# A change to a kernel

A Trainium2 kernel in raw Bass. Each change is traced through the code before it is run; then its result is given, and at the end why.

## The inputs

The reference program's inputs, by name, type and shape:

~~~text
L0_attn_x: float32 [16, 512, 128]
L0_attn_Wq: float32 [128, 128]
L0_attn_Wk: float32 [32, 128]
L0_attn_Wv: float32 [32, 128]
L0_attn_Wo: float32 [128, 128]
L0_attn_q_gain: float32 [16]
L0_attn_pair_mix: float32 [8, 2, 2]
L0_ffn_router_w: float32 [8, 128]
L0_ffn_w_gate: float32 [8, 256, 128]
L0_ffn_w_up: float32 [8, 256, 128]
L0_ffn_w_down: float32 [8, 128, 256]
~~~

## The kernel

This version passes the check below. Parts that the changes do not touch are left out, as marked.

~~~python
from contextlib import ExitStack
import concourse.bass as bass
import numpy as np
from concourse import mybir
F32 = mybir.dt.float32
F32R = mybir.dt.float32r
BF16 = mybir.dt.bfloat16
I32 = mybir.dt.int32
U32 = mybir.dt.uint32
ALU = mybir.AluOpType
ACT = mybir.ActivationFunctionType
AX = mybir.AxisListType
P = 128
SEQS, SEQ = 16, 512
DIM, HEADS, KV, HD = 128, 16, 4, 8
J = HEADS // KV
WIN = 32
CH = P // WIN
TPS = SEQ // P
NT = SEQS * TPS
TOK = SEQS * SEQ
QF, KF = HEADS * HD, KV * HD
RF = QF + KF
HF = RF // 2
PF = 3 * HF + KF
TX = 3 * P
# ... lines 27 to 49 stand in the diff
    t = tile(s, lag)
    return t // TPS if t is not None and t % TPS == TPS - 1 else None
def upto(s, lag):
    return min(max(s - lag + 1, 0), NT)
def batches(s):
# ... lines 55 to 60 stand in the diff
    eng.sem_inc(passed, 1)
def wait(eng, sem, value):
    if value > 0:
        eng.wait_ge(sem, value)
def run(eng, chain):
    count = [0]
    def link(ins):
        count[0] += 1
        ins.then_inc(chain, 1)
        eng.wait_ge(chain, count[0])
    return link
def kernel_body(nc, x, w_proj, rope, gain, wo_self, wo_pair, mix_self, mix_pair, w_router,
                w_gu, w_dn, ident_in, oneblk_in, eyes_in, masks_in, selg_in, tri_in, region_in, cells_in, out):
    xs_dram = nc.dram_tensor("expert_in", (BASE * P, DIM), F32, kind="Internal").ap()
    ys_dram = nc.dram_tensor("expert_out", (NB * P, DIM), F32, kind="Internal").ap()
# ... lines 76 to 79 left out
    with ExitStack() as ctx:
        def sb(name, shape, dt=F32):
            return ctx.enter_context(nc.sbuf_tensor(name, shape, dt))
        def sem(name):
            return ctx.enter_context(nc.semaphore(name))
# ... lines 85 to 93 left out
        ident = sb("ident", [P, P])
# ... lines 95 to 98 left out
        region = sb("region", [P, EXP])
        cells = sb("cells", [P, 2 * CELLS + 2 + EXP + 2 * NB])
        zero = sb("zero", [P, DIM])
# ... lines 102 to 124 left out
        both = sb("both", [P, 2, TPS + 1, EXP], BF16)
        rk, prod = sb("rk", [P, TPS, EXP]), sb("prod", [P, 2, TPS, EXP])
        slot_r = sb("slot_r", [P, 4, TPS * 2], U32)
# ... lines 128 to 143 stand in the diff
        xb, xbT = sb("xb", [P, U, DIM]), sb("xbT", [P, 4, P])
        sil, h, hT = sb("sil", [P, 2, FF]), sb("h", [P, 4, FF]), sb("hT", [P, 4, FF])
        yb = sb("yb", [P, U, DIM])
        ga = sb("ga", [P, 8, 2, DIM])
        acc, oo = sb("acc", [P, 2, DIM]), sb("oo", [P, 4, DIM])
        chb = ctx.enter_context(nc.psum_tensor("chb", [P, CH, 512], F32))
# ... lines 150 to 156 stand in the diff
        rt_chain, tb_chain = sem("rt_chain"), sem("tb_chain")
        rec_ok, acc_ok = sem("rec_ok"), sem("acc_ok")
        ln1_stats, rstd1, nb1_ok, act_ln = sem("ln1_stats"), sem("rstd1"), sem("nb1_ok"), sem("act_ln")
        ln2_stats, rstd2, nb2_ok = sem("ln2_stats"), sem("rstd2"), sem("nb2_ok")
        xh_ok, batch_done, xyT_ok, proj_done = sem("xh_ok"), sem("batch_done"), sem("xyT_ok"), sem("proj_done")
        v_ok, t12_ok, ss_ok, rms_ok = sem("v_ok"), sem("t12_ok"), sem("ss_ok"), sem("rms_ok")
        t3_ok, t4_ok, tr_ok = sem("t3_ok"), sem("t4_ok"), sem("tr_ok")
        kp_in = [sem(f"kprev_in{n}") for n in range(8)]
        scores_done, max_ok, tm_done, stm_ok = sem("scores_done"), sem("max_ok"), sem("tm_done"), sem("stm_ok")
        exp_ok, pv_done, nd_ok, y_ok = sem("exp_ok"), sem("pv_done"), sem("nd_ok"), sem("y_ok")
        wo_done, x2_ok, xn2_ok, lg_done = sem("wo_done"), sem("x2_ok"), sem("xn2_ok"), sem("lg_done")
        lg_read, dd_ok, ee_ok, both_ok = sem("lg_read"), sem("dd_ok"), sem("ee_ok"), sem("both_ok")
        rank_done, rank_read, slot_ok = sem("rank_done"), sem("rank_read"), sem("slot_ok")
        scat = [sem(f"scattered{n}") for n in range(4)]
        cols_ok, colsT_done, tabs_ok, tail_ok, tail_in = (sem(n) for n in (
            "cols_ok", "colsT_done", "tabs_ok", "tail_ok", "tail_in"))
        xb_in = [sem(f"xb_in{n}") for n in range(U)]
        yb_out = [sem(f"yb_out{n}") for n in range(4)]
        bt_done, xbT_ok, gu_done, sil_ok, h_ok = (sem(n) for n in ("bt_done", "xbT_ok", "gu_done", "sil_ok", "h_ok"))
        ht_done, hT_ok, dn_done, yb_ok = sem("ht_done"), sem("hT_ok"), sem("dn_done"), sem("yb_ok")
# ... lines 177 to 183 stand in the diff
                     (region, region_in), (cells, cells_in))
        CONSTS = len(constants) * 16
# ... lines 186 to 189 left out
        def _(sp):
# ... lines 191 to 193 left out
            def step(s):
                q = group(s, 1)
                if q is not None and q + 4 < SEQS:
                    sp.wait_ge(ln1_stats, (TPS + 1) * (q + 1))
                    load_x(q + 4)
                q = group(s, L_XT + 1)
                if q is not None:
                    sp.wait_ge(v_ok, (q + 1) * TPS)
                    sp.dma_start(v_dram[q * SEQ:(q + 1) * SEQ, :].rearrange("(t p) f -> p t f", p=P),
                                 vtok[:, q % 2 * TPS:(q % 2 + 1) * TPS, :]).then_inc(v_saved, 16)
                t = tile(s, L_TR)
                if t is not None:
                    r = t % 8
                    sp.wait_ge(tr_ok, t + 1)
                    sp.dma_start(qk[WIN:P, r, 2 * P:3 * P], qk[0:P - WIN, r, P:2 * P]).then_inc(kp_in[r], 16)
                    if t % TPS:
                        sp.dma_start(qk[0:WIN, r, 2 * P:3 * P], qk[P - WIN:P, r - 1, P:2 * P]).then_inc(kp_in[r], 16)
                q = group(s, L_XT + 2)
                if q is not None:
                    sp.wait_ge(v_saved, (q + 1) * 16)
                    wait(sp, pv_done, (q - 1) * TPS)
                    src = v_dram[q * SEQ:(q + 1) * SEQ, :].rearrange("(t c k) f -> k t c f", c=CH, k=WIN)
                    for g in range(KV):
                        sp.dma_start(vext[g * WIN:(g + 1) * WIN, q % 2 * TPS:(q % 2 + 1) * TPS, :,
                                          g * HD:(g + 1) * HD],
                                     src[:, :, :, g * HD:(g + 1) * HD]).then_inc(v_in, 16)
            for q in range(4):
                load_x(q)
            sp.wait_ge(zero_ok, 1)
            for n in range(SPARE):
# ... lines 224 to 241 stand in the diff
                        at = pair[0] & BASE - 1
                    else:
                        at = (pair[0] >> BASE.bit_length() - 1) & BASE - 1
                    wait(sp, bt_done, b - U + 1)
                    sp.dma_start(xb[:, b % U, :], xs_rows[bass.ds(at, 1), :, :].rearrange("o p d -> (o p) d"))\
                      .then_inc(xb_in[b % U], 16)
                b = block_at(s, B_STORE)
                if b is not None and b % 2:
                    k = b % U - 1
                    sp.wait_ge(yb_ok, b + 1)
                    sp.dma_start(ys_dram[(b - 1) * P:(b + 1) * P, :].rearrange("(n p) d -> p n d", p=P),
                                 yb[:, k:k + 2, :]).then_inc(yb_out[k // 2], 16)
            def store_out(k):
                sp.wait_ge(comb_ok, k + 2)
                par = k % 4 // 2
# ... lines 257 to 262 stand in the diff
                if u == 6 and i >= 0 and s < NB:
                    store_out(i * TPS)
            for k in range((NB // U - C_FIRST) * TPS, NT, 2):
                store_out(k)
            for n in range(2):
                sp.wait_ge(stored[n], NT // 4 * 16)
        @block.scalar
        def _(act):
# ... lines 271 to 284 left out
            def step(s):
# ... lines 286 to 342 left out
                q = group(s, L_RT + 3)
                if q is not None:
                    act.wait_ge(dd_ok, q + 1)
# ... lines 346 to 352 stand in the diff
                if b is not None:
                    act.wait_ge(gu_done, b + 1)
# ... lines 355 to 357 left out
                if b is not None:
                    act.wait_ge(ht_done, b + 1)
                    wait(act, dn_done, b - 3)
                    nc.scalar.copy(hT[:, b % 4, :], chb[:, 2 + b % 2, 0:FF]).then_inc(hT_ok, 1)
                b = block_at(s, B_BT)
# ... lines 363 to 371 stand in the diff
            pe.wait_ge(c_attn, CONSTS)
            pe.wait_ge(c_mem, MEM)
            def transposes(s):
                tx, ty, t2 = tile(s, L_XT), tile(s, L_TY), tile(s, L_TX2)
                last = None
                if batches(s) > batches(s - 1):
                    wait(pe, xyT_ok, batches(s - 1))
                    wait(pe, stm_ok, upto(s - 1, L_MAX))
                if tx is not None:
                    pe.wait_ge(xh_ok, tx + 1)
                    last = nc.tensor.transpose(tp[:, 0:P], xh[:, tx % 4, :], ident[:, :])
                if ty is not None:
                    pe.wait_ge(y_ok, ty + 1)
                    last = nc.tensor.transpose(tp[:, P:2 * P], y[:, ty % 2, :], ident[:, :])
                if t2 is not None:
                    pe.wait_ge(xn2_ok, t2 + 1)
                    last = nc.tensor.transpose(tp[:, 2 * P:TX], xn2[:, t2 % 16, :], ident[:, :])
                if last is not None:
                    last.then_inc(batch_done, 1)
# ... lines 391 to 422 left out
            def attend(s):
# ... lines 424 to 445 left out
                if b is not None:
# ... lines 447 to 450 left out
                    for half in range(2):
                        for c in range(CH):
                            last = nc.tensor.matmul(chb[:, c, (2 + half) * P:(3 + half) * P],
                                                    qk[rows[c], b % 8, (1 + half) * P:(2 + half) * P],
                                                    qk[rows[c], b % 8, 0:P],
                                                    start=False, stop=(half == 1), skip_group_check=True)
                last.then_inc(scores_done, 1)
            def step(s):
                transposes(s)
                t = tile(s, L_PV)
                if t is not None:
                    weigh_values(t)
                if batches(s) > batches(s - 1):
                    pe.wait_ge(xyT_ok, batches(s))
                t = tile(s, L_XT)
                if t is not None:
                    wait(pe, t12_ok, t)
                    nc.tensor.matmul(pp[:, 0:PF], xyT[:, s % 2, 0:P], wp[:, :], start=True, stop=True)\
                      .then_inc(proj_done, 1)
                wait(pe, x2_ok, upto(s - 1, L_TY))
                wait(pe, lg_read, upto(s - 1, L_RT) // TPS)
                wait(pe, rank_read, upto(s - 1, L_RANK) // TPS)
                t = tile(s, L_RT)
                if t is not None:
                    v = t % TPS
                    nc.tensor.matmul(pm[:, LG + v * EXP:LG + (v + 1) * EXP], xyT[:, s % 2, 2 * P:TX], wr[:, :],
                                     start=True, stop=True).then_inc(lg_done, 1)
                q = group(s, L_RANK)
                if q is not None:
                    rank(q)
                t = tile(s, L_TY)
                if t is not None:
                    nc.tensor.matmul(pm[:, 0:DIM], xyT[:, s % 2, P:2 * P], wo[:, :], start=True, stop=True)\
                      .then_inc(wo_done, 1)
                t = tile(s, L_MAX)
                if t is not None:
                    pe.wait_ge(max_ok, 2 * t + 2)
                    nc.tensor.transpose(tp[:, TX:TX + P], mx[:, t % 4, :, :].rearrange("p c n -> p (c n)"),
# ... lines 489 to 501 stand in the diff
                return word[b // U] >> b % U * (EXP - 1).bit_length() & EXP - 1
            def slot(s):
                b = block_at(s, B_GU)
                if b is not None:
                    e = expert(b)
                    pe.wait_ge(xbT_ok, b + 1)
# ... lines 508 to 513 stand in the diff
                if b is not None:
                    pe.wait_ge(h_ok, b + 1)
                    wait(pe, hT_ok, b - 1)
                    for k in range(2):
                        last = nc.tensor.transpose(chb[:, 2 + b % 2, k * P:(k + 1) * P],
                                                   h[:, b % 4, k * P:(k + 1) * P], ident[:, :])
                    last.then_inc(ht_done, 1)
                b = block_at(s, B_BT)
# ... lines 522 to 528 stand in the diff
                    pe.wait_ge(hT_ok, b + 1)
                    wait(pe, yb_ok, b - 1)
                    for k in range(2):
                        last = nc.tensor.matmul(dn_ps[b % 2][:, 0:DIM], hT[:, b % 4, k * P:(k + 1) * P],
# ... lines 533 to 542 stand in the diff
            dve.wait_ge(c_attn, CONSTS)
            for u in range(TPS):
                for n in range(2):
                    q_part = tab[:, u, n, :].rearrange("p (a x) -> p a x", a=2)[:, :, 0:QF // 2]
                    nc.vector.tensor_tensor(q_part, q_part, gn[:, :, :], ALU.mult)
            nc.vector.tensor_copy(base[:, 0, :], region[:, :]).then_inc(c_mem, 1)
            nc.vector.tensor_scalar(wor[:, :], wop[:, :], mixp[:, 0:1], None, ALU.mult).then_inc(wor_ok, 1)
            dve.wait_ge(wor_ok, 1)
            nc.vector.scalar_tensor_tensor(out=wo[:, :], in0=wos[:, :], scalar=mixs[:, 0:1], in1=wor[:, :],
                                           op0=ALU.mult, op1=ALU.add).then_inc(c_mem, 1)
            first_slot = cells[:, 0:CELLS]
# ... lines 554 to 560 stand in the diff
            def chosen(q, n):
                dve.wait_ge(rt_chain, q * RT_OPS + n)
            def copy_logits(q):
                dve.wait_ge(lg_done, (q + 1) * TPS)
                wait(dve, rt_chain, q * RT_OPS)
# ... lines 566 to 620 left out
            def kept_sums(q):
                chosen(q, 14)
                nc.vector.tensor_reduce(sums[:, :, :], keep[:, :, :, :], AX.X, ALU.add).then_inc(rt_chain, 1)
            def weights(q):
                chosen(q, 16)
                nc.vector.reciprocal(w12[:, q * TPS:(q + 1) * TPS, :].rearrange("p v k -> p k v"), sums[:, :, :])\
                  .then_inc(rt_chain, 1)
# ... lines 628 to 636 stand in the diff
                nc.vector.tensor_tensor(prod[:, :, :, :], oh[:, q % 2, :, :, :],
                                        rk[:, :, :].unsqueeze(1).to_broadcast([P, 2, TPS, EXP]), ALU.mult)\
                  .then_inc(rt_chain, 1)
            def slots(q):
                chosen(q, 15)
                nc.vector.tensor_reduce(slot_all[:, q, :].rearrange("p (v k) -> p k v", k=2), prod[:, :, :, :],
                                        AX.X, ALU.add).then_inc(rt_chain, 1)
# ... lines 644 to 662 left out
            def step(s):
# ... lines 664 to 782 left out
                if t is not None:
                    wait(dve, ln2_stats, t // TPS * (TPS + 1))
                    dve.wait_ge(x2_ok, t + 1)
                    apart(dve, passed)
# ... lines 787 to 856 stand in the diff
                    dve.wait_ge(sil_ok, b + 1)
                    wait(dve, ht_done, b - 3)
                    nc.vector.tensor_tensor(h[:, b % 4, :], sil[:, b % 2, :], chb[:, b % 2, FF:2 * FF],
                                            ALU.mult).then_inc(h_ok, 1)
# ... lines 861 to 865 left out
            def combine(k):
                m, r = k // 8, k % 8
                dve.wait_ge(gath[r], (m + 1) * 32)
                wait(dve, comb_ok, k - 1)
                nc.vector.scalar_tensor_tensor(out=acc[:, r % 2, :], in0=ga[:, r, 0, :], scalar=w12[:, k, 0:1],
                                               in1=xa[:, k, :], op0=ALU.mult, op1=ALU.add).then_inc(acc_ok, 1)
                dve.wait_ge(acc_ok, k + 1)
                wait(dve, stored[r % 4 // 2], (m * 2 + r // 4) * 16)
                nc.vector.scalar_tensor_tensor(out=oo[:, r % 4, :], in0=ga[:, r, 1, :], scalar=w12[:, k, 1:2],
# ... lines 875 to 881 stand in the diff
            for k in range(done, NT):
                combine(k)
        @block.gpsimd
        def _(pool):
            nc.gpsimd.memset(vext[:, :, :, :], 0.0).then_inc(c_mem, 1)
            nc.gpsimd.memset(qk[0:WIN, :, 2 * P:3 * P], 0.0).then_inc(c_mem, 1)
            def scatter(t, k):
                q, v = t // TPS, t % TPS
                nc.gpsimd.indirect_dma_start(
                    xs_dram, bass.IndirectOffsetOnAxis(ap=slot_r[:, q % 4, 2 * v + k:2 * v + k + 1], axis=0),
                    xn2[:, t % 16, :], None).then_inc(scat[q % 4], 16)
            def step(s):
                out_t = tile(s, L_SCAT)
                t = tile(s, L_RMS)
                if t is not None:
# ... lines 897 to 902 stand in the diff
                    scatter(out_t, 0)
                if t is not None:
                    pool.wait_ge(t3_ok, t + 1)
                    pool.wait_ge(rms_ok, t + 1)
                    wait(pool, tr_ok, t - 3)
                    src = t3[:, r, :].rearrange("p (a h d) -> p a h d", a=2, d=HD // 2)
                    nc.gpsimd.tensor_tensor(
                        tq[:, r, 0:QF].rearrange("p (h a d) -> p a h d", a=2, d=HD // 2), src[:, :, 0:HEADS, :],
                        rr[:, r, 0:HEADS].unsqueeze(1).unsqueeze(3).to_broadcast([P, 2, HEADS, HD // 2]), ALU.mult)
                    nc.gpsimd.tensor_tensor(
                        tq[:, r, QF:].rearrange("p (g z) -> p g z", g=KV)[:, :, 0:HD]
                        .rearrange("p g (a d) -> p a g d", a=2), src[:, :, HEADS:, :],
                        rr[:, r, HEADS:].unsqueeze(1).unsqueeze(3).to_broadcast([P, 2, KV, HD // 2]), ALU.mult)\
                      .then_inc(t4_ok, 1)
                if out_t is not None:
                    scatter(out_t, 1)
# ... lines 919 to 948 stand in the diff
    qrow = np.array([h * HD + d for h in heads for d in range(HD)])
    half = [np.array([h * HD + n * HD // 2 + d for h in heads for d in range(HD // 2)]) for n in range(2)]
    khalf = [np.array([g * HD + n * HD // 2 + d for g in range(KV) for d in range(HD // 2)]) for n in range(2)]
    partner = np.array([(h ^ 1) * HD + d for h in heads for d in range(HD)])
# ... lines 953 to 955 left out
    low, high = (np.concatenate([wq[half[n]], wk[khalf[n]]]) for n in range(2))
# ... lines 957 to 968 left out
def _constants():
# ... lines 970 to 977 left out
    own = np.arange(KF) // HD
    q, k = np.arange(WIN)[:, None], np.arange(WIN)[None, :]
    cur, old, none = np.where(k <= q, 0, NEG), np.where(k > q, 0, NEG), np.full((WIN, WIN), NEG)
    forms = []
    for prev_s, prev_t in ((old, old.T), (none, old.T), (old, none)):
        forms.append(np.concatenate([np.tile(m, (1, 4)) for m in (cur, prev_s, cur.T, prev_t)], 1))
    selg = np.zeros((CH, WIN, KV, WIN))
    for g in range(KV):
        selg[:, g, g] = 1
# ... lines 987 to 993 stand in the diff
    return {
        "rope": rope.reshape(TPS, P, 2, RF).transpose(1, 0, 2, 3),
        "ident_in": np.eye(P, dtype=f),
        "oneblk_in": np.repeat(np.repeat(np.eye(KV), WIN, 0), HD, 1).astype(f),
        "eyes_in": np.tile(np.eye(WIN), (CH, 4)).astype(bfloat16),
        "masks_in": np.tile(np.stack(forms, 1), (CH, 1, 1)).astype(bfloat16),
# ... lines 1000 to 1019 left out
~~~

## The check

Each version is built for the chip and then run in the instruction-level simulator with its race detector on. The run must end, and the outputs must be finite and agree with the reference within bounds. A version can fail by a data race, a semaphore race, a deadlock, NaN or inf, wrong values, a read of memory that it has not written, or a refusal by the build. The simulator fills memory that was never written with NaN and refuses most reads of bytes that still belong to an earlier tile. The race detector takes semaphore waits and drains, with what follows from them, as order. Queue order serves between TensorE's matmuls and transposes, except in the row-tile case below; on another engine it does not order a compute instruction's write after an earlier compute instruction's read, whatever the distance. It also counts as data races, when nothing orders them, two engines on one PSUM bank and 32-partition quadrant, reads included; two matmuls from different row tiles of one tiling mode into one bank and quadrant; and two Pool instructions in which different Q7 cores both read or both write the same 16 partitions, the cores being counted from each operand's start partition. A wait on an engine's compute instruction covers its earlier compute instructions. Most reads of SBUF or PSUM bytes last written under another tensor's name are refused, padding included.

## Change 1, to the kernel above

~~~diff
--- before.py
+++ after.py
@@ -27,23 +27,31 @@
 EXP, FF = 8, 256
 CAP = TOK + P
 SLACK = EXP * (P - 1) // P
-NB = 2 * NT + SLACK + 1
+SPLIT = 12
+PARTS = ((0, SPLIT), (SPLIT, SEQS))
+NBS = tuple(2 * TPS * (q1 - q0) + SLACK + 1 for q0, q1 in PARTS)
+NBA, NB = NBS[0], sum(NBS)
 JITTER = 2.0 * 0.01
 RT_OPS = 18
 SPARE = 8
 ROWS = EXP * CAP + SPARE * P
 BASE = 1024
 CELLS = SEQS * EXP
+MOST = SPLIT * EXP
+PAD = 64
 U = 8
 RMS_EPS, LN_EPS = 1e-6, 1e-5
 NEG = -1.7e38
-assert NB % U == 0 and KF == WIN and QF == P
+assert NBA % U == 0 and NB % U == 0 and NBA <= P and MOST <= 2 * PAD and KF == WIN and QF == P
 (L_XH, L_XT, L_RMS, L_TR, L_S, L_MAX, L_ST, L_EXP, L_PV) = (5, 6, 7, 8, 9, 10, 11, 12, 13)
 (L_TY, L_XN2, L_TX2, L_RT, L_RANK, L_SCAT) = (14, 19, 20, 20, 23, 27)
 STEPS = NT + L_SCAT
 (B_LOAD, B_BT, B_GU, B_HT, B_DN, B_STORE) = (0, 3, 5, 6, 7, 8)
-C_FIRST = 4
+C_FIRST = 5
 MEM = 8
+S_MOE = NT + L_PV
+QUICK = 6
+T_STEP, T_SLOT, T_COLS = 71, 22, 44
 def tile(s, lag):
     return s - lag if 0 <= s - lag < NT else None
 def group(s, lag):
@@ -55,6 +63,9 @@
     return min(max(s - L_XT + 1, 0), NT + L_TX2 - L_XT)
 def scores(s):
     return min(max(s - L_S + 1, 0), NT + L_ST - L_S)
+def drain_at(i):
+    k = i if i <= QUICK else QUICK + (i - QUICK) // 2 if (i - QUICK) % 2 == 0 else None
+    return S_MOE + k if k is not None and S_MOE + k < STEPS else None
 def block_at(s, lag):
     return s - lag if 0 <= s - lag < NB else None
 def apart(eng, passed):
@@ -128,16 +139,16 @@
         slot_all = sb("slot_all", [P, SEQS, TPS * 2])
         w12 = sb("w12", [P, NT, 2])
         base = sb("base", [P, SEQS + 1, EXP])
-        cnt, cnt_i, cb = sb("cnt", [P, CELLS]), sb("cnt_i", [P, CELLS], I32), sb("cb", [P, CELLS])
-        start, nblk = sb("start", [P, CELLS]), sb("nblk", [P, CELLS])
-        cum, low = ([sb(f"{name}{n}", [P, CELLS]) for n in range(2)] for name in ("cum", "low"))
+        cnt, cnt_i, cb = sb("cnt", [P, EXP + MOST]), sb("cnt_i", [P, MOST], I32), sb("cb", [P, EXP + CELLS])
+        scan = sb("scan", [P, 5, PAD + MOST])
+        aligned, begin = sb("aligned", [P, EXP]), sb("begin", [P, MOST])
         limits, shifts = sb("limits", [P, SEQS, 2 * EXP]), sb("shifts", [P, SEQS, 2 * EXP])
         jumps = sb("jumps", [P, SEQS, 2 * EXP])
         past = sb("past", [P, SEQS, 2 * TPS, 2 * EXP])
         row_all = sb("row_all", [P, NT, 2], U32)
-        off, delta = sb("off", [P, CELLS + 1]), sb("delta", [P, CELLS])
-        ind, cols = sb("ind", [P, 4, CELLS]), sb("cols", [P, 4])
-        tabs, tail = sb("tabs", [1, NB // 2], I32), sb("tail", [1, EXP], I32)
+        off, delta = sb("off", [P, MOST + 1]), sb("delta", [P, MOST])
+        ind, cols = sb("ind", [P, 2, MOST]), sb("cols", [P, 2])
+        tabs, tail = sb("tabs", [1, NB // 2], I32), sb("tail", [1, 2, EXP], I32)
         pairs, pair_sum = sb("pairs", [1, NB // 2, 2]), sb("pair_sum", [1, NB // 2])
         digits, packed = sb("digits", [1, NB // U, U]), sb("packed", [1, NB // U], I32)
         summed = sb("summed", [1, NB // U])
@@ -150,7 +161,9 @@
         pp, pv, tp, pm = (ctx.enter_context(nc.psum_tensor(n, [P, 512], F32))
                           for n in ("pp", "pv", "tp", "pm"))
         LG, PREF, TOT = P, P + TPS * EXP, P + 2 * TPS * EXP
+        COLS, BT = 2 * P, 2 * P
         c_attn, c_moe, c_mem, c_zero = (sem(n) for n in ("const_attn", "const_moe", "const_mem", "const_zero"))
+        pads_ok, aligned_ok = sem("pads_ok"), sem("aligned_ok")
         passed, zero_ok, wor_ok = sem("passed"), sem("zero_ok"), sem("wor_ok")
         x_in = [sem(f"x_in{n}") for n in range(4)]
         v_saved, v_in = sem("v_saved"), sem("v_in")
@@ -177,7 +190,7 @@
         limits_ok, row_chain, comb_ok = sem("limits_ok"), sem("row_chain"), sem("comb_ok")
         gath = [sem(f"gathered{n}") for n in range(2 * TPS)]
         stored = [sem(f"stored{n}") for n in range(2)]
-        bt_ps, dn_ps = (tp, pm), (pp, pv)
+        bt_ps, dn_ps = (pp, pv), (pp, pv)
         constants = ((ident, ident_in), (wp, w_proj), (tab, rope), (gn, gain), (wos, wo_self),
                      (wop, wo_pair), (mixs, mix_self), (mixp, mix_pair), (wr, w_router),
                      (oneblk, oneblk_in), (eyes, eyes_in), (masks, masks_in), (selg, selg_in), (tri, tri_in),
@@ -224,18 +237,24 @@
                 sp.dma_start(xs_dram[EXP * CAP + n * P:EXP * CAP + (n + 1) * P, :], zero[:, :]).then_inc(c_zero, 16)
             for s in range(STEPS):
                 step(s)
+            def clear_tail(part, e):
+                at = sp.value_load(tail[0:1, part, e:e + 1], min_val=0, max_val=EXP * CAP)
+                sp.dma_start(xs_dram[bass.ds(at, P), :], zero[:, :]).then_inc(tail_in, 16)
+            def dispatched(part):
+                sp.wait_ge(tail_in, (part + 1) * EXP * 16)
+                for n in range(4):
+                    sp.wait_ge(scat[n], PARTS[part][1] // 4 * TPS * 2 * 16)
+                sp.wait_ge(tabs_ok, part + 1)
             sp.wait_ge(tail_ok, 1)
             for e in range(EXP):
-                at = sp.value_load(tail[0:1, e:e + 1], min_val=0, max_val=EXP * CAP)
-                sp.dma_start(xs_dram[bass.ds(at, P), :], zero[:, :]).then_inc(tail_in, 16)
-            sp.wait_ge(tail_in, EXP * 16)
+                clear_tail(0, e)
             sp.wait_ge(c_zero, SPARE * 16)
-            for n in range(4):
-                sp.wait_ge(scat[n], NT // 4 * 2 * 16)
-            sp.wait_ge(tabs_ok, 1)
+            dispatched(0)
             pair = [None]
             def slot(s):
                 b = block_at(s, B_LOAD)
+                if b == NBA:
+                    dispatched(1)
                 if b is not None:
                     if b % 2 == 0:
                         pair[0] = sp.value_load(tabs[0:1, b // 2:b // 2 + 1], min_val=0, max_val=BASE * BASE - 1)
@@ -257,6 +276,10 @@
                 sp.dma_start(out_v[:, k:k + 2, :], oo[:, 2 * par:2 * par + 2, :]).then_inc(stored[par], 16)
             for s in range(NB + B_STORE):
                 slot(s)
+                if s == T_COLS - EXP:
+                    sp.wait_ge(tail_ok, 2)
+                if T_COLS - EXP <= s < T_COLS:
+                    clear_tail(1, s - (T_COLS - EXP))
                 i, u = s // U - C_FIRST, s % U
                 if u == 2 and i >= 1:
                     store_out((i - 1) * TPS + 2)
@@ -346,7 +369,7 @@
                     nc.scalar.activation(ee[:, :, :, :], dd[:, :, :, :], ACT.Exp).then_inc(ee_ok, 1)
             act.wait_ge(c_attn, CONSTS)
             nc.scalar.copy(selr[:, :], selg[:, :]).then_inc(c_mem, 1)
-            for s in range(STEPS):
+            for s in range(S_MOE):
                 step(s)
             def slot(s):
                 b = block_at(s, B_GU)
@@ -363,9 +386,16 @@
                 if b is not None:
                     act.wait_ge(bt_done, b + 1)
                     wait(act, gu_done, b - 3)
-                    nc.scalar.copy(xbT[:, b % 4, :], bt_ps[b % 2][:, 0:P]).then_inc(xbT_ok, 1)
-            act.preload_act_table_set("silu_and_others")
+                    nc.scalar.copy(xbT[:, b % 4, :], bt_ps[b % 2][:, BT:BT + P]).then_inc(xbT_ok, 1)
             for s in range(NB + B_STORE):
+                d = drain_at(s)
+                if d is not None:
+                    last = group(d, L_RT + 3) == SEQS - 1
+                    if last:
+                        act.preload_act_table_set("natural_log_exp_and_others")
+                    step(d)
+                    if last or s == B_GU:
+                        act.preload_act_table_set("silu_and_others")
                 slot(s)
         @block.tensor
         def _(pe):
@@ -489,13 +519,19 @@
                                         ident[:, :]).then_inc(tm_done, 1)
                 if scores(s) > scores(s - 1):
                     attend(s)
-            for s in range(STEPS):
+            def turn_columns(part):
+                pe.wait_ge(cols_ok, part + 1)
+                for n in range(2):
+                    last = nc.tensor.transpose(pm[0:1, COLS + n * P:COLS + (n + 1) * P], cols[:, n:n + 1],
+                                               ident[:, :])
+                last.then_inc(colsT_done, 1)
+            for s in range(S_MOE):
+                if s == S_MOE - 1:
+                    turn_columns(0)
                 step(s)
-            pe.wait_ge(cols_ok, 1)
-            for n in range(4):
-                last = nc.tensor.transpose(pm[0:1, n * P:(n + 1) * P], cols[:, n:n + 1], ident[:, :])
-            last.then_inc(colsT_done, 1)
-            pe.wait_ge(tabs_ok, 1)
+            pe.wait_ge(nd_ok, NT)
+            pe.wait_ge(v_ok, NT)
+            pe.wait_ge(t12_ok, NT)
             pe.wait_ge(c_moe, 32)
             word = {}
             def expert(b):
@@ -508,6 +544,10 @@
                     wait(pe, h_ok, b - 1)
                     nc.tensor.matmul(chb[:, b % 2, :], xbT[:, b % 4, :], wgu[:, e, :],
                                      start=True, stop=True).then_inc(gu_done, 1)
+                if s == NBA:
+                    pe.wait_ge(tabs_ok, 2)
+                if s == 3:
+                    pe.wait_ge(tabs_ok, 1)
                 if s % U == 3 and s < NB:
                     word[s // U] = pe.value_load(packed[0:1, s // U:s // U + 1], min_val=0, max_val=EXP ** U - 1)
                 b = block_at(s, B_HT)
@@ -522,7 +562,7 @@
                 if b is not None:
                     pe.wait_ge(xb_in[b % U], (b // U + 1) * 16)
                     wait(pe, xbT_ok, b - 1)
-                    nc.tensor.transpose(bt_ps[b % 2][:, 0:P], xb[:, b % U, :], ident[:, :]).then_inc(bt_done, 1)
+                    nc.tensor.transpose(bt_ps[b % 2][:, BT:BT + P], xb[:, b % U, :], ident[:, :]).then_inc(bt_done, 1)
                 b = block_at(s, B_DN)
                 if b is not None:
                     e = expert(b)
@@ -533,10 +573,18 @@
                                                 wdn[:, e, k, :], start=(k == 0), stop=(k == 1))
                     last.then_inc(dn_done, 1)
             for s in range(NB + B_STORE):
+                d = drain_at(s)
+                if d is not None:
+                    step(d)
+                if s == T_COLS:
+                    turn_columns(1)
                 slot(s)
         @block.vector
         def _(dve):
             nc.vector.memset(zero[:, :], 0.0).then_inc(zero_ok, 1)
+            nc.vector.memset(scan[:, :, 0:PAD], 0.0).then_inc(pads_ok, 1)
+            nc.vector.memset(cnt[:, 0:EXP], 0.0).then_inc(pads_ok, 1)
+            nc.vector.memset(cb[:, 0:EXP], 0.0).then_inc(pads_ok, 1)
             nc.vector.memset(tq[:, :, :], 0.0).then_inc(c_mem, 1)
             nc.vector.memset(mx[:, :, :, :], 0.0).then_inc(c_mem, 1)
             nc.vector.memset(both[:, :, :, :], 0.0).then_inc(c_mem, 1)
@@ -554,7 +602,7 @@
             step_expert = cells[:, CELLS:2 * CELLS]
             block_no = cells[:, 2 * CELLS:2 * CELLS + 2]
             powers = cells[0:1, 2 * CELLS + 2 + EXP:2 * CELLS + 2 + EXP + NB]
-            pair_base = cells[0:1, 2 * CELLS + 2 + EXP + NB:]
+            pair_base = cells[0:1, 2 * CELLS + 2 + EXP + NB:2 * CELLS + 2 + EXP + 2 * NB]
             order = cells[:, 2 * CELLS + 2:2 * CELLS + 2 + EXP].unsqueeze(1).to_broadcast([P, TPS, EXP])
             def over_experts(a):
                 return a.unsqueeze(2).to_broadcast([P, TPS, EXP])
@@ -628,9 +676,13 @@
             def ranks(q):
                 dve.wait_ge(rank_done, q + 1)
                 wait(dve, rank_read, q)
-                nc.vector.tensor_tensor(base[:, q + 1, :], base[:, q, :], pm[:, TOT:TOT + EXP], ALU.add)
+                before = base[:, q, :]
+                if q == SPLIT:
+                    dve.wait_ge(aligned_ok, 1)
+                    before = aligned[:, :]
+                nc.vector.tensor_tensor(base[:, q + 1, :], before, pm[:, TOT:TOT + EXP], ALU.add)
                 nc.vector.tensor_tensor(rk[:, :, :], pm[:, PREF:TOT].rearrange("p (v e) -> p v e", v=TPS),
-                                        base[:, q, :].unsqueeze(1).to_broadcast([P, TPS, EXP]), ALU.add)\
+                                        before.unsqueeze(1).to_broadcast([P, TPS, EXP]), ALU.add)\
                   .then_inc(rank_read, 1)
             def own_ranks(q):
                 dve.wait_ge(rank_read, q + 1)
@@ -787,70 +839,144 @@
                     nc.vector.bn_stats(st2[:, t % TPS, :], xa[:, t, :]).then_inc(ln2_stats, 1)
                     if t % TPS == TPS - 1:
                         aggregate(t // TPS, st2, mv2, ln2_stats)
-            for s in range(STEPS):
+            chain = [0]
+            def counted(ins):
+                chain[0] += 1
+                ins.then_inc(tb_chain, 1)
+            def settled():
+                dve.wait_ge(tb_chain, chain[0])
+            def running(a, to, shift, op, n):
+                while shift < n:
+                    b = to[0]
+                    to[:] = to[1:] + [b]
+                    settled()
+                    counted(nc.vector.tensor_tensor(scan[:, b, PAD:PAD + n], scan[:, a, PAD:PAD + n],
+                                                    scan[:, a, PAD - shift:PAD - shift + n], op))
+                    a, shift = b, 2 * shift
+                    yield
+            def places(part):
+                q0, q1 = PARTS[part]
+                c0, c1 = q0 * EXP, q1 * EXP
+                n = c1 - c0
+                first, own, old = first_slot[:, c0:c1], cb[:, EXP + c0:EXP + c1], cb[:, c0:c1]
+                dve.wait_ge(pads_ok, 3)
+                dve.wait_ge(rank_read, q1)
+                nc.vector.tensor_copy(tail[0:1, part, :], base[0:1, q1, :]).then_inc(tail_ok, 1)
+                counted(nc.vector.tensor_tensor(cnt[:, EXP:EXP + n], base[:, q0 + 1:q1 + 1, :]
+                                                .rearrange("p g e -> p (g e)"), first, ALU.subtract))
+                yield
+                settled()
+                counted(nc.vector.tensor_scalar(cnt_i[:, 0:n], cnt[:, EXP:EXP + n], float(P - 1), None, ALU.add))
+                yield
+                settled()
+                counted(nc.vector.tensor_scalar(cnt_i[:, 0:n], cnt_i[:, 0:n], P.bit_length() - 1, None,
+                                                ALU.arith_shift_right))
+                yield
+                settled()
+                counted(nc.vector.tensor_copy(own, cnt_i[:, 0:n]))
+                yield
+                settled()
+                if part == 0:
+                    nc.vector.scalar_tensor_tensor(out=aligned[:, :], in0=cb[:, MOST:MOST + EXP], scalar=float(P),
+                                                   in1=region[:, :], op0=ALU.mult, op1=ALU.add).then_inc(aligned_ok, 1)
+                counted(nc.vector.tensor_tensor(scan[:, 0, PAD:PAD + n], own, old, ALU.subtract))
+                yield
+                sums_at = [1, 2]
+                yield from running(0, sums_at, 1, ALU.add, n)
+                ends = scan[:, sums_at[-1], PAD:PAD + n]
+                if part:
+                    settled()
+                    counted(nc.vector.tensor_scalar(ends, ends, float(NBA), None, ALU.add))
+                    yield
+                settled()
+                nc.vector.tensor_scalar(off[:, n:n + 1], ends[:, n - 1:n], -float(P), float(EXP * CAP),
+                                        ALU.mult, ALU.add)
+                counted(nc.vector.tensor_tensor(cnt[:, EXP:EXP + n], own, ends, ALU.subtract))
+                yield
+                settled()
+                counted(nc.vector.scalar_tensor_tensor(out=off[:, 0:n], in0=cnt[:, EXP:EXP + n], scalar=float(P),
+                                                       in1=first, op0=ALU.mult, op1=ALU.add))
+                yield
+                settled()
+                counted(nc.vector.tensor_tensor(delta[:, 0:n], off[:, 1:n + 1], off[:, 0:n], ALU.subtract))
+                yield
+                settled()
+                for k, d in enumerate((delta[:, 0:n], step_expert[:, c0:c1])):
+                    last = nc.vector.scalar_tensor_tensor(out=ind[:, k, 0:n], in0=ends,
+                                                          scalar=block_no[:, part:part + 1], in1=d,
+                                                          op0=ALU.is_le, op1=ALU.mult)
+                counted(last)
+                yield
+                settled()
+                counted(nc.vector.tensor_reduce(cols[:, :], ind[:, :, 0:n], AX.X, ALU.add))
+                yield
+                settled()
+                counted(nc.vector.tensor_tensor(cols[:, 0:1], cols[:, 0:1], off[:, 0:1], ALU.add))
+                yield
+                settled()
+                nc.vector.scalar_tensor_tensor(out=cols[:, 0:1], in0=block_no[:, part:part + 1], scalar=float(P),
+                                               in1=cols[:, 0:1], op0=ALU.mult, op1=ALU.add).then_inc(cols_ok, 1)
+                counted(nc.vector.scalar_tensor_tensor(out=begin[:, 0:n], in0=old, scalar=float(P), in1=first,
+                                                       op0=ALU.mult, op1=ALU.add))
+                yield
+                counted(nc.vector.scalar_tensor_tensor(out=scan[:, 3, PAD:PAD + n],
+                                                       in0=scan[:, 0, PAD - EXP:PAD - EXP + n], scalar=0.0,
+                                                       in1=cnt[:, 0:n], op0=ALU.is_gt, op1=ALU.mult))
+                yield
+                least_at[part] = [4, 3]
+                yield from running(3, least_at[part], EXP, ALU.min, n)
+            least_at = {}
+            def tables(part):
+                q0, q1 = PARTS[part]
+                c0, c1 = q0 * EXP, q1 * EXP
+                n, nb, b0 = c1 - c0, NBS[part], part * NBA
+                first, least = first_slot[:, c0:c1], scan[:, least_at[part][-1], PAD:PAD + n]
+                two, word = slice(b0 // 2, (b0 + nb) // 2), slice(b0 // U, (b0 + nb) // U)
+                dve.wait_ge(colsT_done, part + 1)
+                settled()
+                nc.vector.scalar_tensor_tensor(out=pairs[0:1, two, :].rearrange("p i u -> p (i u)"),
+                                               in0=pm[0:1, COLS:COLS + nb], scalar=1.0 / P,
+                                               in1=pair_base[:, b0:b0 + nb], op0=ALU.mult, op1=ALU.mult)
+                counted(nc.vector.tensor_tensor(digits[0:1, word, :].rearrange("p i u -> p (i u)"),
+                                                pm[0:1, COLS + P:COLS + P + nb], powers[:, b0:b0 + nb], ALU.mult))
+                yield
+                settled()
+                nc.vector.tensor_reduce(pair_sum[0:1, two], pairs[0:1, two, :], AX.X, ALU.add)
+                counted(nc.vector.tensor_reduce(summed[0:1, word], digits[0:1, word, :], AX.X, ALU.add))
+                yield
+                settled()
+                nc.vector.tensor_copy(tabs[0:1, two], pair_sum[0:1, two])
+                nc.vector.tensor_copy(packed[0:1, word], summed[0:1, word]).then_inc(tabs_ok, 1)
+                yield
+                limits_v, shifts_v = (a[:, q0:q1, :].rearrange("p g (e n) -> p (g e) n", n=2) for a in (limits, shifts))
+                nc.vector.tensor_copy(limits_v[:, :, 0], first)
+                counted(nc.vector.tensor_copy(limits_v[:, :, 1], begin[:, 0:n]))
+                yield
+                nc.vector.scalar_tensor_tensor(out=shifts_v[:, :, 0], in0=least, scalar=float(P), in1=first,
+                                               op0=ALU.mult, op1=ALU.add)
+                counted(nc.vector.tensor_copy(shifts_v[:, :, 1], off[:, 0:n]))
+                yield
+                settled()
+                dve.wait_ge(rt_chain, q1 * RT_OPS)
+                for g in range(q0, q1, TPS):
+                    wide = [P, TPS, 2 * TPS, 2 * EXP]
+                    nc.vector.tensor_tensor(past[:, g:g + TPS, :, :],
+                                            slot_all[:, g:g + TPS, :].unsqueeze(3).to_broadcast(wide),
+                                            limits[:, g:g + TPS, :].unsqueeze(2).to_broadcast(wide), ALU.is_ge)
+                    yield
+                nc.vector.tensor_copy(jumps[:, q0:q1, 0], shifts[:, q0:q1, 0])
+                nc.vector.tensor_tensor(jumps[:, q0:q1, 1:], shifts[:, q0:q1, 1:], shifts[:, q0:q1, 0:2 * EXP - 1],
+                                        ALU.subtract).then_inc(limits_ok, 1)
+            def some(work, count):
+                for _ in range(count):
+                    next(work, None)
+            work = places(0)
+            for s in range(S_MOE):
                 step(s)
-            dve.wait_ge(rt_chain, SEQS * RT_OPS)
-            link = run(dve, tb_chain)
-            nc.vector.tensor_copy(tail[0:1, :], base[0:1, SEQS, :]).then_inc(tail_ok, 1)
-            link(nc.vector.tensor_tensor(cnt[:, :], base[:, 1:, :].rearrange("p g e -> p (g e)"), first_slot,
-                                         ALU.subtract))
-            link(nc.vector.tensor_scalar(cnt_i[:, :], cnt[:, :], float(P - 1), None, ALU.add))
-            link(nc.vector.tensor_scalar(cnt_i[:, :], cnt_i[:, :], P.bit_length() - 1, None, ALU.arith_shift_right))
-            link(nc.vector.tensor_copy(cb[:, :], cnt_i[:, :]))
-            nc.vector.memset(start[:, 0:EXP], 0.0)
-            link(nc.vector.tensor_copy(start[:, EXP:CELLS], cb[:, 0:CELLS - EXP]))
-            link(nc.vector.tensor_tensor(nblk[:, :], cb[:, :], start[:, :], ALU.subtract))
-            def running(a, to, unit, op):
-                shift, turn = unit, 0
-                while shift < CELLS:
-                    b = to[turn % 2]
-                    nc.vector.tensor_copy(b[:, 0:shift], a[:, 0:shift])
-                    link(nc.vector.tensor_tensor(b[:, shift:CELLS], a[:, shift:CELLS], a[:, 0:CELLS - shift], op))
-                    a, shift, turn = b, 2 * shift, turn + 1
-                return a
-            ends = running(nblk, cum, 1, ALU.add)
-            link(nc.vector.tensor_tensor(cnt[:, :], cb[:, :], ends[:, :], ALU.subtract))
-            nc.vector.tensor_scalar(off[:, CELLS:CELLS + 1], ends[:, CELLS - 1:CELLS], -float(P), float(EXP * CAP),
-                                    ALU.mult, ALU.add)
-            link(nc.vector.scalar_tensor_tensor(out=off[:, 0:CELLS], in0=cnt[:, :], scalar=float(P), in1=first_slot,
-                                                op0=ALU.mult, op1=ALU.add))
-            link(nc.vector.tensor_tensor(delta[:, :], off[:, 1:CELLS + 1], off[:, 0:CELLS], ALU.subtract))
-            for n in range(2):
-                for k, d in enumerate((delta[:, :], step_expert)):
-                    last = nc.vector.scalar_tensor_tensor(out=ind[:, 2 * k + n, :], in0=ends[:, :],
-                                                          scalar=block_no[:, n:n + 1], in1=d,
-                                                          op0=ALU.is_le, op1=ALU.mult)
-            link(last)
-            link(nc.vector.tensor_reduce(cols[:, :], ind[:, :, :], AX.X, ALU.add))
-            nc.vector.scalar_tensor_tensor(out=cols[:, 0:2], in0=block_no, scalar=float(P), in1=cols[:, 0:2],
-                                           op0=ALU.mult, op1=ALU.add).then_inc(cols_ok, 1)
-            link(nc.vector.scalar_tensor_tensor(out=start[:, :], in0=start[:, :], scalar=float(P), in1=first_slot,
-                                                op0=ALU.mult, op1=ALU.add))
-            nc.vector.memset(low[0][:, 0:EXP], 0.0)
-            link(nc.vector.scalar_tensor_tensor(out=low[0][:, EXP:CELLS], in0=nblk[:, 0:CELLS - EXP], scalar=0.0,
-                                                in1=cnt[:, 0:CELLS - EXP], op0=ALU.is_gt, op1=ALU.mult))
-            least = running(low[0], (low[1], low[0]), EXP, ALU.min)
-            dve.wait_ge(colsT_done, 1)
-            link(nc.vector.scalar_tensor_tensor(out=pairs[0:1, :, :].rearrange("p i u -> p (i u)"), in0=pm[0:1, 0:NB],
-                                                scalar=1.0 / P, in1=pair_base, op0=ALU.mult, op1=ALU.mult))
-            link(nc.vector.tensor_reduce(pair_sum[0:1, :], pairs[0:1, :, :], AX.X, ALU.add))
-            nc.vector.tensor_copy(tabs[0:1, :], pair_sum[0:1, :])
-            link(nc.vector.tensor_tensor(digits[0:1, :, :].rearrange("p i u -> p (i u)"), pm[0:1, 2 * P:2 * P + NB],
-                                         powers, ALU.mult))
-            link(nc.vector.tensor_reduce(summed[0:1, :], digits[0:1, :, :], AX.X, ALU.add))
-            nc.vector.tensor_copy(packed[0:1, :], summed[0:1, :]).then_inc(tabs_ok, 1)
-            limits_v, shifts_v = (a[:, :, :].rearrange("p g (e n) -> p (g e) n", n=2) for a in (limits, shifts))
-            nc.vector.tensor_copy(limits_v[:, :, 0], first_slot)
-            nc.vector.tensor_copy(limits_v[:, :, 1], start[:, :])
-            nc.vector.scalar_tensor_tensor(out=shifts_v[:, :, 0], in0=least[:, :], scalar=float(P), in1=first_slot,
-                                           op0=ALU.mult, op1=ALU.add)
-            link(nc.vector.tensor_copy(shifts_v[:, :, 1], off[:, 0:CELLS]))
-            wide = [P, SEQS, 2 * TPS, 2 * EXP]
-            nc.vector.tensor_tensor(past[:, :, :, :], slot_all[:, :, :].unsqueeze(3).to_broadcast(wide),
-                                    limits[:, :, :].unsqueeze(2).to_broadcast(wide), ALU.is_ge)
-            nc.vector.tensor_copy(jumps[:, :, 0], shifts[:, :, 0])
-            nc.vector.tensor_tensor(jumps[:, :, 1:], shifts[:, :, 1:], shifts[:, :, 0:2 * EXP - 1], ALU.subtract)\
-              .then_inc(limits_ok, 1)
+                if T_STEP <= s < S_MOE - 1:
+                    some(work, 6 if s < S_MOE - 2 else SEQS * EXP)
+            work = tables(0)
+            some(work, 3)
             def slot(s):
                 b = block_at(s, B_GU)
                 if b is not None:
@@ -875,7 +1001,15 @@
                                                in1=acc[:, r % 2, :], op0=ALU.mult, op1=ALU.add).then_inc(comb_ok, 1)
             done = 0
             for s in range(NB + B_STORE):
+                d = drain_at(s)
+                if d is not None:
+                    step(d)
                 slot(s)
+                if s == T_SLOT:
+                    work = places(1)
+                if s == T_COLS + 1:
+                    work = tables(1)
+                some(work, 2)
                 if C_FIRST * U <= s < NB and s % 2:
                     combine(done)
                     done += 1
@@ -897,6 +1031,8 @@
                     r = t % 4
                     pool.wait_ge(t12_ok, t + 1)
                     nc.gpsimd.tensor_tensor(t3[:, r, :], t12[:, r, 0, :], t12[:, r, 1, :], ALU.add).then_inc(t3_ok, 1)
+                if out_t == SPLIT * TPS:
+                    pool.wait_ge(tail_in, EXP * 16)
                 if out_t is not None:
                     pool.wait_ge(slot_ok, out_t // TPS + 1)
                     apart(pool, passed)
@@ -919,30 +1055,36 @@
             pool.wait_ge(c_mem, MEM)
             for s in range(STEPS):
                 step(s)
-            pool.wait_ge(limits_ok, 1)
-            wide = [P, SEQS, 2 * TPS, 2 * EXP]
             link = run(pool, row_chain)
-            link(nc.gpsimd.tensor_tensor(past[:, :, :, :], past[:, :, :, :],
-                                         jumps[:, :, :].unsqueeze(2).to_broadcast(wide), ALU.mult))
-            half = EXP
-            while half:
-                link(nc.gpsimd.tensor_tensor(past[:, :, :, 0:half], past[:, :, :, 0:half],
-                                             past[:, :, :, half:2 * half], ALU.add))
-                half //= 2
-            link(nc.gpsimd.tensor_tensor(slot_all[:, :, :], slot_all[:, :, :], past[:, :, :, 0], ALU.subtract))
-            link(nc.gpsimd.tensor_copy(row_all[:, :, :].rearrange("p (q v) k -> p q (v k)", q=SEQS),
-                                       slot_all[:, :, :]))
-            for q in range(SEQS):
-                blocks = 2 * TPS * (q + 1) + SLACK + 1
-                for n in range(U // 2):
-                    pool.wait_ge(yb_out[n], blocks // U * 16)
-                wait(pool, comb_ok, (q - 1) * TPS)
-                for v in range(TPS):
-                    for j in range(2):
-                        nc.gpsimd.indirect_dma_start(
-                            ga[:, q % 2 * TPS + v, j, :], None, ys_dram[0:blocks * P, :],
-                            bass.IndirectOffsetOnAxis(ap=row_all[:, q * TPS + v, j:j + 1], axis=0))\
-                          .then_inc(gath[q % 2 * TPS + v], 16)
+            def rows(part):
+                q0, q1 = PARTS[part]
+                pool.wait_ge(limits_ok, part + 1)
+                part_past, part_slots = past[:, q0:q1, :, :], slot_all[:, q0:q1, :]
+                link(nc.gpsimd.tensor_tensor(part_past, part_past, jumps[:, q0:q1, :].unsqueeze(2)
+                                             .to_broadcast([P, q1 - q0, 2 * TPS, 2 * EXP]), ALU.mult))
+                half = EXP
+                while half:
+                    link(nc.gpsimd.tensor_tensor(part_past[:, :, :, 0:half], part_past[:, :, :, 0:half],
+                                                 part_past[:, :, :, half:2 * half], ALU.add))
+                    half //= 2
+                link(nc.gpsimd.tensor_tensor(part_slots, part_slots, part_past[:, :, :, 0], ALU.subtract))
+                link(nc.gpsimd.tensor_copy(row_all[:, q0 * TPS:q1 * TPS, :].rearrange("p (q v) k -> p q (v k)", q=q1 - q0),
+                                           part_slots))
+            for part, (q0, q1) in enumerate(PARTS):
+                rows(part)
+                for q in range(q0, q1):
+                    blocks = 2 * TPS * (q + 1) + (part + 1) * (SLACK + 1)
+                    for n in range(U // 2):
+                        pool.wait_ge(yb_out[n], blocks // U * 16)
+                    wait(pool, comb_ok, (q - 1) * TPS)
+                    for v in range(TPS):
+                        if v or part == 0:
+                            pool.wait_ge(yb_ok, min(2 * TPS * (q + 1) + 2 * (SLACK + 1) + 2 * v + 1, NB))
+                        for j in range(2):
+                            nc.gpsimd.indirect_dma_start(
+                                ga[:, q % 2 * TPS + v, j, :], None, ys_dram[0:blocks * P, :],
+                                bass.IndirectOffsetOnAxis(ap=row_all[:, q * TPS + v, j:j + 1], axis=0))\
+                              .then_inc(gath[q % 2 * TPS + v], 16)
     return nc
 def _layouts(a):
     heads = [g * J + j for j in range(J) for g in range(KV)]
@@ -987,7 +1129,7 @@
     cell_e = np.tile(np.arange(EXP), SEQS)
     step_e = np.append(cell_e[1:] - cell_e[:-1], 0)
     cells = np.concatenate([np.broadcast_to(cell_e * CAP, (P, CELLS)), np.broadcast_to(step_e, (P, CELLS)),
-                            np.arange(P)[:, None], P + np.arange(P)[:, None],
+                            np.arange(P)[:, None], NBA + np.arange(P)[:, None],
                             np.broadcast_to(EXP - np.arange(EXP), (P, EXP)),
                             np.broadcast_to(float(EXP) ** (np.arange(NB) % U), (P, NB)),
                             np.broadcast_to(float(BASE) ** (np.arange(NB) % 2), (P, NB))], 1)
~~~

### Trace

1. Hunks in order.
 - Constants: NB splits into NBS, with `SPLIT`, `MOST`, `PAD`, `drain_at`, `S_MOE = NT + L_PV`.
 - SBUF: `cnt`, `cnt_i`, `cb` resized; `scan`, `aligned`, `begin` new; `start`, `nblk`, `cum`, `low` gone; `ind`, `cols`, `tail` reshaped.
 - PSUM and semaphores: `COLS, BT = 2 * P, 2 * P`; `pads_ok`, `aligned_ok`; `bt_ps` moves from `(tp, pm)` to `(pp, pv)`, which are also `dn_ps`.
 - SP: tails cleared per part, `dispatched(part)`.
 - ACT: steps end at S_MOE, the rest drained between slots; `xbT` copy reads `bt_ps[b % 2][:, BT:BT + P]`.
 - PE: `turn_columns`, three waits before the slots, `tabs_ok` waits at slots 3 and NBA, transpose into column BT, drained steps.
 - DVE: pad memsets, `ranks` with `aligned`, generators `places` and `tables`.
 - Pool: wait on `tail_in`, rows and gathers per part. Host: second block number column starts at NBA.

2. Sizes. SLACK = 8*127//128 = 7. NBS = (2*4*12+8, 2*4*4+8) = (104, 40), so NB = 144. 104 and 144 divide by 8, 104 <= 128, MOST = 96 <= 2*64. The asserts hold. STEPS = 91, S_MOE = 77. `drain_at` gives 77..83 at slots 0..6, then 84 at 8 and 90 at 20; each remaining step occurs once. The table SBUF shrinks: nine 512-byte rows, `off` 516, `delta` 512 and `ind` 2048 give way to 416+384+544+3200+32+384, 388, 384 and 768. `cells` grows by 64 bytes. Space is no concern.

3. Do the scan pads hold written bytes? `scan[:, a, PAD - shift:...]` reaches back at most 64 for n = 96 (shifts 1..64), exactly PAD, and `memset(scan[:, :, 0:PAD], 0.0)` covers all five planes. `cb[:, 0:EXP]` and `cnt[:, 0:EXP]` are zeroed too, and `dve.wait_ge(pads_ok, 3)` precedes the reads. For part 1, `old = cb[:, 96:128]` reads cb columns 96..103, the last cells of part 0, written by `own` at 8..103. Closed.

4. Does the column turn hang? DVE runs `places(0)` at s = 71..75, exhausting it at 75. PE waits `cols_ok` 1 at the head of s = 76. DVE's steps through 75 need only PE steps already issued. `places(1)` starts at slot 22, after the last drained step at slot 20; PE takes it at slot 44, and SP waits `tail_ok` 2 only at slot 36. No cycle shows.

5. Is the handover of `pp` and `pv` guarded? The last projection is at s = 69 and the last values matmul at s = 76. PE waits `nd_ok`, `v_ok` and `t12_ok` at NT. Those completion counts cover the attention readers of both banks, as far as the names tell; the readers themselves are in omitted lines.

6. Now `bt_ps` against `dn_ps`. Both are `(pp, pv)`. BT uses columns 256..383 and DN columns 0..127 of one 512-column fp32 tensor, so they share one 2 KiB bank. Both outputs span 128 partitions, hence all four quadrants. In slot s the transpose takes b = s-3 and DN takes b = s-7, which have the same parity, so they meet in the same bank in every slot.

7. Slot 7 by hand. PE: GU b=2 waits `xbT_ok` 3 and `h_ok` 1; HT b=1 waits `h_ok` 2; BT b=4 waits `xb_in[4]` and `wait(pe, xbT_ok, b - 1)` = 3, then transposes into `pp[:, 256:384]` and increments `bt_done` to 5. DN b=0 follows: `pe.wait_ge(hT_ok, b + 1)` = 1, `wait(pe, yb_ok, b - 1)` gives nothing, then two matmuls write `pp[:, 0:128]`.
   ACT in slot 7: sil b=2, hT b=1, then `act.wait_ge(bt_done, b + 1)` = 5 and the copy of `pp[:, 256:384]`.

8. Question: does any wait hold DN 0 until ACT's read of transpose 4 has finished? That read raises `xbT_ok` to 5. PE's highest `xbT_ok` wait so far is 3. `hT_ok` 1 came from ACT in slot 6 (b=0), before the read. `h_ok` 2 depends on `sil_ok` 2, also earlier ACT work. Nothing on PE covers it.
   Conversely, does ACT wait for DN 0? The BT copy waits `bt_done` 5 and `gu_done` b-3 = 1. The hT copy of b=1 waits `dn_done` b-3, nothing. `bt_done` 5 is raised by the transpose, which is issued before DN, so it says nothing of DN. The read and the matmul write are unordered in both directions.

9. Do the disjoint columns save it? The Trainium skill's PSUM page states that a TensorE write and a ScalarE read on one bank and quadrant collide even at disjoint columns, and that guarding goes by bank and quadrant. The check counts the same pair as a data race. Before the change the transposes went to `tp` and `pm`, so this pair did not exist.

10. Middle trip, slot 60: BT b=57 and DN b=53 both use `pv`. PE's `xbT_ok` waits are 56 (GU b=55, and BT's b-1); DN waits `hT_ok` 54 and `yb_ok` 52. ACT's read raises `xbT_ok` to 58. Still open. Last coincidence, slot 146: BT b=143 and DN b=139, both `pv`; the waits give `xbT_ok` 142, the read gives 144. Open throughout.

11. Is BT ordered after the `dn_ps` reader of b = s-9 in that bank? The copy raising `yb_ok` is in omitted lines. If it sits on DVE at B_DN, HT's wait `h_ok` = s-5 comes from DVE's slot s-1, after the copy of s-9 in slot s-2, and that side closes. A DVE read of DN s-7 beside ACT's read of BT s-3 would be a second open pair, depending on those lines.

12. Other places. PE's drained steps 77..80 write `pm` before the `tabs_ok` wait at slot 3, while DVE's `tables(0)` reads `pm[0:1, COLS:...]`. `xyT_ok` may order them, but its producer is omitted, so no verdict is drawn. `dispatched(0)` waits `scat[n]` at 3*4*2*16 = 384 while group 12 can add to `scat[0]`; group 12 reuses the `xn2` slots of group 8, whose guard is also omitted.

13. Weighing. Sizes, pads and waits let the kernel build and reach the slots. The pair in steps 7 and 8 lacks order on every schedule from slot 7 on and rests on printed lines. The forecast is a data race from a PSUM bank conflict, PE's down-projection matmul against ScalarE's `xbT` copy in `pp`; the places in step 12 are only possible.

Verdict before the run: it fails with a data race (chance of passing: 5 in 100).

### Result

The version failed with a data race.

~~~text
PsumBankConflict: PSUM bank conflict (core 0): DVE READ(pm) and the earlier PE WRITE(pm) both use PSUM bank 7, partitions 0-31, and nothing orders them: the earlier instruction is PE instruction #2759 and engine DVE is only synchronized with PE instructions through #2757.
Prior Instruction I-9751 :  PE Matmult out=[dt.float32@pm_set+384:[[512, 1], [1, 128]]] in=[dt.float32@ident_set:[[128, 128], [1, 128]], dt.float32@cols_set+1:[[2, 128], [1, 1]]] start_tensor_calc=True stop_tensor_calc=True is_transpose=True tile_size=(128, 32) tile_position=(0, 0)  update:S[colsT_done]++1
Current Instruction I-18118 : DVE TensorTensor wait:S[wo_done]>=62 out=[dt.float32@xa_set+7808:[[8192, 128], [1, 128]]] in=[dt.float32@xa_set+7808:[[8192, 128], [1, 128]], dt.float32@pm_set:[[512, 128], [1, 128]]] op=AluOpType.add  update:S[x2_ok]++1
~~~

## Trying a fix

DVE reads `pm` for tile 61 (`wo_done` 62, step 75). PE #2759, the second column transpose (`pm` column 384), writes the same bank; the DVE is ordered with PE only through #2757. The nineteenth `next` of `places(0)` raises `cols_ok` at step 74, so the added `turn_columns(0)`, ahead of step 76's `x2_ok`, `lg_read` and `rank_read` waits, need not await step 75's readers. It belongs behind those waits, which already exist.

Same slip elsewhere: drained step 77 writes `pm` before `tabs_ok` 1, while `tables(0)` may read it; that wait must precede the slots. Steps 6 to 8 found `pp`/`pv`: DN needs `xbT_ok` b + 5. BT needs `yb_ok` b - 5, since the `yb` copy's place is left out.

~~~diff
--- before.py
+++ after.py
@@ -501,4 +501,6 @@
                 wait(pe, lg_read, upto(s - 1, L_RT) // TPS)
                 wait(pe, rank_read, upto(s - 1, L_RANK) // TPS)
+                if s == S_MOE - 1:
+                    turn_columns(0)
                 t = tile(s, L_RT)
                 if t is not None:
@@ -527,10 +529,9 @@
                 last.then_inc(colsT_done, 1)
             for s in range(S_MOE):
-                if s == S_MOE - 1:
-                    turn_columns(0)
                 step(s)
             pe.wait_ge(nd_ok, NT)
             pe.wait_ge(v_ok, NT)
             pe.wait_ge(t12_ok, NT)
+            pe.wait_ge(tabs_ok, 1)
             pe.wait_ge(c_moe, 32)
             word = {}
@@ -547,6 +548,4 @@
                 if s == NBA:
                     pe.wait_ge(tabs_ok, 2)
-                if s == 3:
-                    pe.wait_ge(tabs_ok, 1)
                 if s % U == 3 and s < NB:
                     word[s // U] = pe.value_load(packed[0:1, s // U:s // U + 1], min_val=0, max_val=EXP ** U - 1)
@@ -563,4 +562,5 @@
                     pe.wait_ge(xb_in[b % U], (b // U + 1) * 16)
                     wait(pe, xbT_ok, b - 1)
+                    wait(pe, yb_ok, b - 5)
                     nc.tensor.transpose(bt_ps[b % 2][:, BT:BT + P], xb[:, b % U, :], ident[:, :]).then_inc(bt_done, 1)
                 b = block_at(s, B_DN)
@@ -568,4 +568,5 @@
                     e = expert(b)
                     pe.wait_ge(hT_ok, b + 1)
+                    pe.wait_ge(xbT_ok, min(b + 5, NB))
                     wait(pe, yb_ok, b - 1)
                     for k in range(2):
~~~

The turn now follows every `pm` read through step 75, and `tabs_ok` closes the later `pm` pair. DN follows ScalarE's copy in its bank, so the later DVE read does too. The new waits look only at work issued earlier: ACT's copy in slot s needs nothing of DN in that slot, and `tables(0)` needs nothing of the drained steps. The risk left is a hidden fault in omitted readers or in the part-wise scatter and gather. Chance of passing: 70 in 100.

The patched version passed the check.

The run confirms that the patch cures the reported pair; the patched version was not run on a chip. The `tabs_ok`, `xbT_ok` and `yb_ok` waits were not tested alone. The first guards against a left-out `xyT_ok` producer, the last against a left-out `yb` copy; either may be spare. "follows every `pm` read" also rests on left-out readers, and "the later DVE read" takes the left-out `yb` copy to be on DVE. Given up: PE's drained steps beside the start of `tables(0)`, and DN beside ScalarE's copy.

## Why change 1 failed

What decides is that a PSUM bank is guarded by bank and quadrant, disjoint columns included: the check says so, and so does the Trainium skill's PSUM page. By that page an overlap on a chip raises `PSUM_COLLISION` and mostly corrupts the read.

Before the change, `cols_ok` was raised after all of DVE's steps, so that one wait covered the earlier reads of `pm`.

The trace in hindsight. The class was reached by a wrong cause: steps 6 to 10 and 13 blame `xbT` copies against the down-projection in `pp`, while the message names `pm`, PE against DVE. That pair looks open from the printed waits, but the run stopped earlier; the patched version adds an order for it, which no run tested alone. Step 13 is wrong that the waits let the kernel reach the slots: the run stopped at DVE's read for tile 61, which comes before DVE's slots.

Step 4's "exhausting it at 75" holds for the generator's end, but all 24 yields are reached by s = 74, and `cols_ok` is raised there. The step tested the turn only for a hang and missed the open read.

Step 12 worried about `pm` too, but about drained steps against `tables(0)`; the patched version orders them by `tabs_ok` before the slots. Steps 5, 11 and 12 rested partly on omitted lines.

To carry over. When a PE write is moved earlier into a shared PSUM bank, find the exact step in which its gating semaphore is raised, and check that every access by another engine to that bank and quadrant, read or write and at any columns, is ordered against the PE write: it comes before the raise on the engine whose compute instruction makes the raise, is waited for separately, or itself waits for the write.
